# Weight preparation of the feed-forward phase: a new interleaved order for the turn, LoRA-add and split tasks, with separate LoRA-B buffers per weight

A Trainium2 kernel in raw Bass, reviewed for correctness before it was run.

## The reference

~~~python
import numpy as np
import jax
import jax.numpy as jnp
def _softmax(x, axis=-1):
    return jax.nn.softmax(x, axis=axis)
def _gelu(x):
    return jax.nn.gelu(x, approximate=True)
def _silu(x):
    return jax.nn.silu(x)
def _sigmoid(x):
    return jax.nn.sigmoid(x)
def _layernorm(x, axis=-1, eps=1e-05):
    m = jnp.mean(x, axis=axis, keepdims=True)
    v = jnp.var(x, axis=axis, keepdims=True)
    return (x - m) / jnp.sqrt(v + eps)
def _scatter_add(tgt, idx, src, axis=0):
    return tgt.at[idx].add(src)
def _segment_sum(src, seg, n):
    return jax.ops.segment_sum(src, seg, n)
kernel_name = 'mk_decoder_postln_d1_seqx_r8_e6f4ec'
def setup_inputs(seed: int=0):
    np.random.seed(seed)
    _w = jnp.asarray
    def _rec_inputs():
        import jax
        import jax.numpy as jnp
        _rk = jax.random.key(seed)
        x = -0.0005207 + 1.001 * jax.random.normal(jax.random.fold_in(_rk, 1), (8, 100, 512), jnp.float32)
        _lenS = 100 - jax.random.randint(jax.random.fold_in(_rk, 7), (8,), 0, max(1, 100 // 4) + 1, jnp.int32)
        _lenS2 = 1444 - jax.random.randint(jax.random.fold_in(_rk, 8), (8,), 0, max(1, 1444 // 4) + 1, jnp.int32)
        _ctx_4096P = jax.random.normal(jax.random.fold_in(_rk, 11), (8, 16, 512), jnp.float32)
        _ctx_4096c = jax.random.dirichlet(jax.random.fold_in(_rk, 511), 0.3 * jnp.ones((16,), jnp.float32), (8, 1444))
        _ctx_4096t = jnp.einsum('bsk,bkd->bsd', _ctx_4096c, _ctx_4096P)
        _ctx_4096t = _ctx_4096t * jax.lax.rsqrt(jnp.mean(jnp.square(_ctx_4096t)) + 1e-12) * 0.953939
        ctx_4096 = -0.00010331 + 0.999899 * (_ctx_4096t + 0.3 * jax.random.normal(jax.random.fold_in(_rk, 611), (8, 1444, 512), jnp.float32))
        return (x, ctx_4096)
    x, ctx_4096 = _rec_inputs()
    def _L0_attn_setup():
        import jax, jax.numpy as jnp
        import numpy as np
        N_STATE = 64
        SEQ_L = 512
        BATCH, HCH = (16, 64)
        DT_MIN, DT_MAX = (0.001, 0.1)
        def _make_DPLR_HiPPO(N):
            P = np.sqrt(1 + 2 * np.arange(N))
            A = P[:, None] * P[None, :]
            A = np.tril(A) - np.diag(np.arange(N))
            nhippo = -A
            p = 0.5 * np.sqrt(2 * np.arange(1, N + 1) + 1.0)
            q = 2 * p
            S = nhippo + p[:, None] * q[None, :]
            Lambda, V = np.linalg.eig(S)
            Vc = V.conj().T
            p_t = Vc @ p
            q_t = Vc @ q.conj()
            return (Lambda, p_t, q_t, Vc)
        def _ri(z):
            return np.stack([z.real, z.imag], axis=-1).astype(np.float32)
        def _cplx(x_ri):
            return x_ri[..., 0] + 1j * x_ri[..., 1]
        def _s4_kernel(Lambda, p, q, B, Ct, step, L):
            Omega = jnp.exp(-2j * jnp.pi * (jnp.arange(L) / L))
            g = 2.0 / step * ((1.0 - Omega) / (1.0 + Omega))
            c = 2.0 / (1.0 + Omega)
            denom = g[:, None] - Lambda[None, :]
            cauchy = lambda v: (v[None, :] / denom).sum(-1)
            k00 = cauchy(Ct.conj() * B)
            k01 = cauchy(Ct.conj() * p)
            k10 = cauchy(q.conj() * B)
            k11 = cauchy(q.conj() * p)
            at_roots = c * (k00 - k01 * (1.0 / (1.0 + k11)) * k10)
            return jnp.fft.ifft(at_roots, L).real
        key = jax.random.key(seed)
        k_u, k_ct, k_b, k_d, k_ls = jax.random.split(key, 5)
        Lambda, p, q, Vc = _make_DPLR_HiPPO(N_STATE)
        u = jax.random.normal(k_u, (BATCH, HCH, SEQ_L), dtype=jnp.float32)
        Ct_ri = jax.random.normal(k_ct, (1, N_STATE, 2), dtype=jnp.float32) / np.sqrt(N_STATE)
        Bp = jax.random.normal(k_b, (N_STATE, 1), dtype=jnp.float32) / np.sqrt(N_STATE)
        D = jax.random.uniform(k_d, (1,), dtype=jnp.float32)
        log_step = jax.random.uniform(k_ls, (1,), dtype=jnp.float32, minval=np.log(DT_MIN), maxval=np.log(DT_MAX))
        return {'u': u, 'Lambda_ri': jnp.asarray(_ri(Lambda)), 'p_ri': jnp.asarray(_ri(p)), 'q_ri': jnp.asarray(_ri(q)), 'Vc_ri': jnp.asarray(_ri(Vc)), 'Ct_ri': Ct_ri, 'Bp': Bp, 'D': D, 'log_step': log_step}
    _L0_attn_all = _L0_attn_setup()
    _L0_attn_in = {k: v for k, v in _L0_attn_all.items() if k in ('Lambda_ri', 'p_ri', 'q_ri', 'Vc_ri', 'Ct_ri', 'Bp', 'D', 'log_step')}
    del _L0_attn_all
    def _L0_xattn_setup():
        import jax, jax.numpy as jnp
        import numpy as np
        import math
        HIDDEN = 512
        N_HEADS = 32
        HEAD_DIM = 128
        N_KV_HEADS = 4
        N_GROUPS = N_HEADS // N_KV_HEADS
        key = jax.random.key(seed)
        ks = jax.random.split(key, 6)
        B, NL, S = (8, 64, 512)
        latents = jax.random.normal(ks[0], (B, NL, HIDDEN), dtype=jnp.float32)
        context = jax.random.normal(ks[1], (B, S, HIDDEN), dtype=jnp.float32)
        scale = 1.0 / math.sqrt(HIDDEN)
        Wq = jax.random.normal(ks[2], (HIDDEN, N_HEADS * HEAD_DIM), dtype=jnp.float32) * scale
        Wk = jax.random.normal(ks[3], (HIDDEN, N_KV_HEADS * HEAD_DIM), dtype=jnp.float32) * scale
        Wv = jax.random.normal(ks[4], (HIDDEN, N_KV_HEADS * HEAD_DIM), dtype=jnp.float32) * scale
        Wo = jax.random.normal(ks[5], (N_HEADS * HEAD_DIM, HIDDEN), dtype=jnp.float32) * scale
        return {'latents': latents, 'context': context, 'Wq': Wq, 'Wk': Wk, 'Wv': Wv, 'Wo': Wo}
    _L0_xattn_all = _L0_xattn_setup()
    _L0_xattn_in = {k: v for k, v in _L0_xattn_all.items() if k in ('Wq', 'Wk', 'Wv', 'Wo')}
    del _L0_xattn_all
    def _L0_ffn_setup():
        import jax, jax.numpy as jnp
        import numpy as np
        DIM = 512
        HID = 1376
        R = 16
        SCALING = 32.0 / 16.0
        def _lora_linear(x, w, a, b):
            base = jnp.einsum('bsd,od->bso', x, w)
            low = jnp.einsum('bsr,or->bso', jnp.einsum('bsd,rd->bsr', x, a), b)
            return base + low * SCALING
        key = jax.random.key(seed)
        ks = jax.random.split(key, 10)
        s_in = 1.0 / np.sqrt(DIM)
        s_hid = 1.0 / np.sqrt(HID)
        return {'x': jax.random.normal(ks[0], (4, 256, DIM), jnp.float32), 'w1': jax.random.normal(ks[1], (HID, DIM), jnp.float32) * s_in, 'w3': jax.random.normal(ks[2], (HID, DIM), jnp.float32) * s_in, 'w2': jax.random.normal(ks[3], (DIM, HID), jnp.float32) * s_hid, 'lora_A1': jax.random.normal(ks[4], (R, DIM), jnp.float32) * s_in, 'lora_B1': jax.random.normal(ks[5], (HID, R), jnp.float32) * 0.02, 'lora_A3': jax.random.normal(ks[6], (R, DIM), jnp.float32) * s_in, 'lora_B3': jax.random.normal(ks[7], (HID, R), jnp.float32) * 0.02, 'lora_A2': jax.random.normal(ks[8], (R, HID), jnp.float32) * s_hid, 'lora_B2': jax.random.normal(ks[9], (DIM, R), jnp.float32) * 0.02}
    _L0_ffn_all = _L0_ffn_setup()
    _L0_ffn_in = {k: v for k, v in _L0_ffn_all.items() if k in ('w1', 'w3', 'w2', 'lora_A1', 'lora_B1', 'lora_A3', 'lora_B3', 'lora_A2', 'lora_B2')}
    del _L0_ffn_all
    return {'x': x, 'ctx_4096': ctx_4096, 'L0_attn_Lambda_ri': _L0_attn_in['Lambda_ri'], 'L0_attn_p_ri': _L0_attn_in['p_ri'], 'L0_attn_q_ri': _L0_attn_in['q_ri'], 'L0_attn_Vc_ri': _L0_attn_in['Vc_ri'], 'L0_attn_Ct_ri': _L0_attn_in['Ct_ri'], 'L0_attn_Bp': _L0_attn_in['Bp'], 'L0_attn_D': _L0_attn_in['D'], 'L0_attn_log_step': _L0_attn_in['log_step'], 'L0_xattn_Wq': _L0_xattn_in['Wq'], 'L0_xattn_Wk': _L0_xattn_in['Wk'], 'L0_xattn_Wv': _L0_xattn_in['Wv'], 'L0_xattn_Wo': _L0_xattn_in['Wo'], 'L0_ffn_w1': _L0_ffn_in['w1'], 'L0_ffn_w3': _L0_ffn_in['w3'], 'L0_ffn_w2': _L0_ffn_in['w2'], 'L0_ffn_lora_A1': _L0_ffn_in['lora_A1'], 'L0_ffn_lora_B1': _L0_ffn_in['lora_B1'], 'L0_ffn_lora_A3': _L0_ffn_in['lora_A3'], 'L0_ffn_lora_B3': _L0_ffn_in['lora_B3'], 'L0_ffn_lora_A2': _L0_ffn_in['lora_A2'], 'L0_ffn_lora_B2': _L0_ffn_in['lora_B2']}
def reference(x, ctx_4096, L0_attn_Lambda_ri, L0_attn_p_ri, L0_attn_q_ri, L0_attn_Vc_ri, L0_attn_Ct_ri, L0_attn_Bp, L0_attn_D, L0_attn_log_step, L0_xattn_Wq, L0_xattn_Wk, L0_xattn_Wv, L0_xattn_Wo, L0_ffn_w1, L0_ffn_w3, L0_ffn_w2, L0_ffn_lora_A1, L0_ffn_lora_B1, L0_ffn_lora_A3, L0_ffn_lora_B3, L0_ffn_lora_A2, L0_ffn_lora_B2):
    import jax
    import jax.numpy as jnp
    def _L0_attn_ref(u, Lambda_ri, p_ri, q_ri, Vc_ri, Ct_ri, Bp, D, log_step):
        import jax, jax.numpy as jnp
        import numpy as np
        N_STATE = 64
        SEQ_L = 512
        BATCH, HCH = (16, 64)
        DT_MIN, DT_MAX = (0.001, 0.1)
        def _make_DPLR_HiPPO(N):
            P = np.sqrt(1 + 2 * np.arange(N))
            A = P[:, None] * P[None, :]
            A = np.tril(A) - np.diag(np.arange(N))
            nhippo = -A
            p = 0.5 * np.sqrt(2 * np.arange(1, N + 1) + 1.0)
            q = 2 * p
            S = nhippo + p[:, None] * q[None, :]
            Lambda, V = np.linalg.eig(S)
            Vc = V.conj().T
            p_t = Vc @ p
            q_t = Vc @ q.conj()
            return (Lambda, p_t, q_t, Vc)
        def _ri(z):
            return np.stack([z.real, z.imag], axis=-1).astype(np.float32)
        def _cplx(x_ri):
            return x_ri[..., 0] + 1j * x_ri[..., 1]
        def _s4_kernel(Lambda, p, q, B, Ct, step, L):
            Omega = jnp.exp(-2j * jnp.pi * (jnp.arange(L) / L))
            g = 2.0 / step * ((1.0 - Omega) / (1.0 + Omega))
            c = 2.0 / (1.0 + Omega)
            denom = g[:, None] - Lambda[None, :]
            cauchy = lambda v: (v[None, :] / denom).sum(-1)
            k00 = cauchy(Ct.conj() * B)
            k01 = cauchy(Ct.conj() * p)
            k10 = cauchy(q.conj() * B)
            k11 = cauchy(q.conj() * p)
            at_roots = c * (k00 - k01 * (1.0 / (1.0 + k11)) * k10)
            return jnp.fft.ifft(at_roots, L).real
        L = u.shape[-1]
        Lambda = _cplx(Lambda_ri)
        p = _cplx(p_ri)
        q = _cplx(q_ri)
        Vc = _cplx(Vc_ri)
        Ct = _cplx(Ct_ri).reshape(-1)
        B = (Vc @ Bp.astype(Vc.dtype)).reshape(-1)
        step = jnp.exp(log_step)[0]
        K = _s4_kernel(Lambda, p, q, B, Ct, step, L).astype(u.dtype)
        n = 2 * L
        y = jnp.fft.irfft(jnp.fft.rfft(u, n=n) * jnp.fft.rfft(K, n=n), n=n)[..., :L]
        return y + D[0] * u
    def _L0_xattn_ref(latents, context, Wq, Wk, Wv, Wo):
        import jax, jax.numpy as jnp
        import numpy as np
        import math
        HIDDEN = 512
        N_HEADS = 32
        HEAD_DIM = 128
        N_KV_HEADS = 4
        N_GROUPS = N_HEADS // N_KV_HEADS
        b, q_len, _ = latents.shape
        kv_len = q_len + context.shape[1]
        hidden_states = jnp.concatenate([context, latents], axis=1)
        q = (latents @ Wq).reshape(b, q_len, N_KV_HEADS, N_GROUPS, HEAD_DIM)
        k = (hidden_states @ Wk).reshape(b, kv_len, N_KV_HEADS, HEAD_DIM)
        v = (hidden_states @ Wv).reshape(b, kv_len, N_KV_HEADS, HEAD_DIM)
        scale = 1.0 / math.sqrt(HEAD_DIM)
        scores = jnp.einsum('bqhgd,bkhd->bhgqk', q, k) * scale
        attn = jax.nn.softmax(scores.astype(jnp.float32), axis=-1).astype(q.dtype)
        out = jnp.einsum('bhgqk,bkhd->bqhgd', attn, v)
        out = out.reshape(b, q_len, N_HEADS * HEAD_DIM)
        return out @ Wo
    def _L0_ffn_ref(x, w1, w3, w2, lora_A1, lora_B1, lora_A3, lora_B3, lora_A2, lora_B2):
        import jax, jax.numpy as jnp
        import numpy as np
        DIM = 512
        HID = 1376
        R = 16
        SCALING = 32.0 / 16.0
        def _lora_linear(x, w, a, b):
            base = jnp.einsum('bsd,od->bso', x, w)
            low = jnp.einsum('bsr,or->bso', jnp.einsum('bsd,rd->bsr', x, a), b)
            return base + low * SCALING
        h1 = _lora_linear(x, w1, lora_A1, lora_B1)
        h3 = _lora_linear(x, w3, lora_A3, lora_B3)
        g = jax.nn.silu(h1) * h3
        return _lora_linear(g, w2, lora_A2, lora_B2)
    x = _layernorm(x + _L0_attn_ref(x, L0_attn_Lambda_ri, L0_attn_p_ri, L0_attn_q_ri, L0_attn_Vc_ri, L0_attn_Ct_ri, L0_attn_Bp, L0_attn_D, L0_attn_log_step), axis=-1)
    x = _layernorm(x + _L0_xattn_ref(x, ctx_4096, L0_xattn_Wq, L0_xattn_Wk, L0_xattn_Wv, L0_xattn_Wo), axis=-1)
    x = _layernorm(x + _L0_ffn_ref(x, L0_ffn_w1, L0_ffn_w3, L0_ffn_w2, L0_ffn_lora_A1, L0_ffn_lora_B1, L0_ffn_lora_A3, L0_ffn_lora_B3, L0_ffn_lora_A2, L0_ffn_lora_B2), axis=-1)
    return x
_drawn_inputs = setup_inputs
def setup_inputs(seed=0):
    import zlib
    import numpy as np
    out = dict(_drawn_inputs(seed))
    spreads = {}
    factors = {'L0_attn_Lambda_ri': 8.0,
     'L0_attn_p_ri': 8.0,
     'L0_attn_q_ri': 8.0,
     'L0_attn_Vc_ri': 8.0,
     'L0_attn_Ct_ri': 8.0,
     'L0_attn_Bp': 8.0}
    for name, (base, spread) in spreads.items():
        noise = np.random.default_rng([zlib.crc32(name.encode()), seed]).standard_normal(out[name].shape)
        drawn = base * np.exp(spread * noise) if base else spread * noise
        out[name] = jnp.asarray(drawn.astype(out[name].dtype))
    for name, factor in factors.items():
        out[name] = (out[name] * factor).astype(out[name].dtype)
    return out
~~~

## The kernel before

This version passed the check below.

Parts that the change does not touch are left out, as marked.

~~~python
import math
from contextlib import ExitStack
import numpy as np
import concourse.bass as bass
from concourse import mybir
FP32 = mybir.dt.float32
FP16 = mybir.dt.float16
BF16 = mybir.dt.bfloat16
ALU = mybir.AluOpType
ACT = mybir.ActivationFunctionType
AX = mybir.AxisListType
B, TOK, DM = 8, 100, 512
NTOK = B * TOK
CTX = 1444
KEYS = CTX + TOK
NH, NKV, HD = 32, 4, 128
G = NH // NKV
HID, RANK = 1376, 16
NST = 64
KC = DM // 128
EPS = 1e-5
LORA = 2.0
NCH = -(-KEYS // 128)
LASTK = KEYS - 128 * (NCH - 1)
NCT = -(-CTX // 128)
KT_N = KEYS // 4
GQ = G * TOK
HALF = GQ // 2
TH = NTOK // 2
SX = 32.0
SW = 512.0
SQ = 32.0
SP_LOG2 = 13
SO = 256.0
SG = 64.0
SR = 1024.0
# ... lines 37 to 57 left out
HB = B // 2
MAKE_AND_TURN = [("make", b) for b in range(HB + 2)] + [("turn", 0), ("make", HB + 2), ("turn", 1), ("make", HB + 3)] + \
                [("turn", b) for b in range(2, B)]
def s4_and_queries(nc, dram):
    with ExitStack() as ctx:
        sb = lambda n, s, d=FP32: ctx.enter_context(nc.sbuf_tensor(n, s, d))
        sem = lambda n: ctx.enter_context(nc.semaphore(n))
# ... lines 65 to 92 left out
        ring = ctx.enter_context(nc.psum_tensor("a_ring", [128, 2, 2, 512], FP32))
        pmisc = ctx.enter_context(nc.psum_tensor("a_misc", [128, 4, 512], FP32))
# ... lines 95 to 111 left out
        def q_schedule(eng, split, evac):
            def group(j, last=False):
                split(j, 1)
                for h in range(4):
# ... lines 116 to 129 left out
        def _(sp):
# ... lines 131 to 152 left out
            for part in range(2):
                sp.dma_start(dram["x1t_d"][part], x1t[:, part]).then_inc(stores[part], 16)
            def group(j, last=False):
                for tl in range(2):
                    if not last:
# ... lines 158 to 171 left out
        def _(dve):
            link = split_chain(dve, s["dve_chain"])
            V = nc.vector
# ... lines 175 to 273 left out
        def _(act):
            A = nc.scalar
# ... lines 276 to 284 left out
            def split_hi(j, tl):
                act.wait_ge(wq_in[tl], 16 * j + 16)
                A.mul(wq16[:, tl, 0], wq32[:, tl], SW).then_inc(s["wsplit_hi"], 1)
            split_hi(0, 0)
            for half in range(2):
# ... lines 290 to 303 left out
        def _(pe):
            T = nc.tensor
# ... lines 306 to 363 left out
PARTS = ((0, 0), (0, 1), (1, 0))
NTASK0 = NCT + NCH + 4
def batch_tasks(has_next):
# ... lines 367 to 372 left out
    return [k1 + [tt[0], vv[0], tt[1], tt[2], vv[1], tt[3], tt[4], tt[5]],
            k2[0:3] + [vv[2], k2[3], tt[6], tt[7], vv[3], tt[8], tt[9], vv[4], tt[10], tt[11]],
            k3[0:3] + vv[5:6] + k3[3:4] + vv[6:9],
            k4[0:3] + vv[9:10] + k4[3:4] + vv[10:13]]
def pair_plan(last):
    plan, n = [], 0
    for bb in range(2):
# ... lines 380 to 383 left out
PLAN, NTASK = pair_plan(False)
PLAN_LAST, _ = pair_plan(True)
AHEAD = 2
SPREAD = 9
LAG = 4
SERVE = 4
BEFORE = 5
# ... lines 391 to 399 left out
POOL_LOW = (5, 9)
# ... lines 401 to 404 left out
def attention(nc, dram):
    with ExitStack() as ctx:
        sb = lambda n, s, d=FP32: ctx.enter_context(nc.sbuf_tensor(n, s, d))
        sem = lambda n: ctx.enter_context(nc.semaphore(n))
# ... lines 409 to 425 left out
        pair = ctx.enter_context(nc.psum_tensor("pair", [128, 2, 2, 512], FP32))
        pv = ctx.enter_context(nc.psum_tensor("pv", [128, 2, 512], FP32))
        misc = ctx.enter_context(nc.psum_tensor("misc", [128, 2, 512], FP32))
# ... lines 429 to 436 left out
        cn_in = (s["cn0"], s["cn1"], s["cn2"])
        def p_part(part, c, r0, r1, c0, c1):
            return pp[r0:r1, c, GQ * part + c0:GQ * part + c1]
        def two(ap):
# ... lines 441 to 464 left out
        def _(sp):
# ... lines 466 to 495 left out
            def store(it, st):
                sp.wait_ge(s["o_lo"], 8 * it + st + 1)
                for part in range(2):
                    sp.dma_start(dram["o_d"][part, st % 4, bass.ds(2 * it + st // 4, 1), :, :].rearrange("o p n -> (o p) n"),
                                 ost[:, st % 2, part, :]).then_inc(outs[st % 2], 16)
            def body(it, plan, last):
                for st in range(8):
                    bb, h, gs = st // 4, st % 4, 8 * it + st
# ... lines 504 to 529 left out
        def _(pe):
            T = nc.tensor
# ... lines 532 to 553 left out
            def scores_chunk(gs, par, c):
# ... lines 555 to 563 left out
                mm.then_inc(s["s_mm"], 1)
            def broadcast(cols, banks):
                for g in range(G):
                    for part in range(2):
# ... lines 568 to 573 left out
            for n, task in enumerate(prologue_tasks):
# ... lines 575 to 578 left out
                elif kind == "V":
                    waits.append((s["task_lo"], i + 1 if i < NCT else NCT))
                    if i == 0:
                        waits.append((s["w_lo"], 2))
# ... lines 583 to 590 left out
            do_task(PLAN[0][0][0], 0, NTASK0, 0, 1)
            def body(it, plan, last):
                base = NTASK0 + NTASK * it
                for st in range(8):
# ... lines 595 to 638 left out
                    for c in range(NCH):
                        by_pool, count = low_count(gs, c)
                        pe.wait_ge(s["p_lo_pool" if by_pool else "p_lo"], count)
                        r = ch_rows(c)
                        for vp, pt in PARTS:
# ... lines 644 to 649 left out
                        if not final:
# ... lines 651 to 653 left out
                            if c == 0 or keys_task > (128 * c - 1) // KT_N:
                                pe.wait_ge(s["task_lo"], base + next(n for t, n in tasks if t[0] == "K" and t[3] == keys_task) + 1)
                            scores_chunk(gs + 1, nst % 2, c)
                        for k in inside.get(c, ()):
# ... lines 658 to 675 left out
        def _(act):
            A = nc.scalar
            def hi(task, n, idx, bpar, hpar):
                act.wait_ge(s["task_mm"], idx + 1)
                A.mul(task_dst(task, bpar, hpar, 0), task_bank(task, n), task_scale(task)).then_inc(s["task_hi"], 1)
            def copy_scores(gs, c):
                act.wait_ge(s["s_mm"], NCH * gs + c + 1)
                r = ch_rows(c)
                A.copy(two(sc[0:r, c, :]), pair[0:r, c % 2, :, 0:HALF]).then_inc(s["s_copied"], 1)
            for w in range(2):
                act.wait_ge(s[("wk_in", "wv_in")[w]], 16)
                A.mul((wk16, wv16)[w][:, 0], w32[:, w], SW).then_inc(s["w_hi"], 1)
            for n, task in enumerate(prologue_tasks):
                hi(task, n - NTASK0, n, 0, 0)
# ... lines 690 to 692 left out
            act.wait_ge(s["const_set"], 3)
            def body(it, plan, last):
                base = NTASK0 + NTASK * it
                for st in range(8):
# ... lines 697 to 715 left out
                    for c in range(NCH):
                        r = ch_rows(c)
                        act.wait_ge(s["sub_done"], NCH * gs + c + 1)
                        if c >= 4:
                            by_pool, count = low_count(gs, c - 4)
                            act.wait_ge(s["p_lo_pool" if by_pool else "p_lo"], count)
                            act.wait_ge(s["acc_done"], (NCH - 1) * gs + max(1, c - 4))
                        A.activation(p32[0:r, c % 4, :], sc[0:r, c, :], ACT.Exp, bias=ebias[0:r, :],
                                     scale=1.0 / (SQ * SQ * math.sqrt(HD))).then_inc(s["exp_done"], 1)
# ... lines 725 to 736 left out
                    act.wait_ge(s["pv_mm"], gs + 1)
                    A.mul(two(o32[:]), pv[:, :, 0:HALF], SO / (2.0 ** SP_LOG2 * SQ * SR)).then_inc(s["o_copied"], 1)
                    nst = st + 1
                    if not final:
# ... lines 741 to 751 left out
        def _(dve):
            V = nc.vector
# ... lines 754 to 757 left out
            def running_max(gs, c):
                r = ch_rows(c)
                dve.wait_ge(s["s_copied"], NCH * gs + c + 1)
                if c >= 2:
                    dve.wait_ge(s["rm_done"], (NCH - 1) * gs + c - 1)
                V.tensor_tensor(rm[0:r, :], sc[0:r, 0, :] if c == 1 else rm[0:r, :], sc[0:r, c, :], ALU.max).then_inc(s["rm_done"], 1)
            V.memset(ebias[:], SP_LOG2 * math.log(2.0)).then_inc(s["const_set"], 1)
            V.memset(ones[:], 2.0 ** -SP_LOG2).then_inc(s["const_set"], 1)
# ... lines 766 to 768 left out
            for w in range(2):
                dve.wait_ge(s["w_hi"], w + 1)
                w16 = (wk16, wv16)[w]
                V.scalar_tensor_tensor(w16[:, 1].rearrange("p c n -> p (c n)"), w32[:, w].rearrange("p c n -> p (c n)"), SW,
                                       w16[:, 0].rearrange("p c n -> p (c n)"), ALU.mult, ALU.subtract).then_inc(s["w_lo"], 1)
            for n, task in enumerate(prologue_tasks):
# ... lines 775 to 777 left out
            lo(PLAN[0][0][0], 0, NTASK0, 0, 1)
            def body(it, plan, last):
                base = NTASK0 + NTASK * it
                for st in range(8):
                    gs = 8 * it + st
                    final = last and st == 7
                    def side(k, tasks, nst):
                        task, n = tasks[k]
# ... lines 786 to 805 left out
                    dve.wait_ge(s["max_mm"], gs + 1)
                    V.tensor_reduce(m32[:], pair[0:TOK, 1, :, :].rearrange("p a (g k) -> p (a g) k", k=128), AX.X, ALU.max).then_inc(s["max_step"], 1)
                    dve.wait_ge(s["max_step"], 2 * gs + 1)
                    V.tensor_copy(mh[:], m32[:]).then_inc(s["max_step"], 1)
                    dve.wait_ge(s["max_step"], 2 * gs + 2)
                    V.tensor_tensor(ml[:], m32[:], mh[:], ALU.subtract).then_inc(s["m_done"], 1)
                    if st > 0:
                        reciprocals(gs - 1)
                    if len(tasks) > 1:
                        side(1, tasks, st)
                    dve.wait_ge(s["mb_copied"], gs + 1)
                    for c in range(AHEAD):
                        subtract(c)
                    for c in range(NCH):
                        if c + AHEAD < NCH:
                            subtract(c + AHEAD)
                        if c >= 1 and c - 1 not in POOL_LOW:
                            p_low(c - 1)
                        for k in serve.get(c, ()):
                            side(k, tasks, st)
                        if c == 0 and st > 0:
                            normalise(gs - 1)
                        if not final and c - LAG - 1 >= 1:
                            running_max(gs + 1, c - LAG - 1)
                    p_low(NCH - 1)
                    if not final:
                        for c in range(max(1, NCH - LAG - 1), NCH):
                            running_max(gs + 1, c)
                    nst = st + 1
                    if not final:
                        if nst < 8:
                            if plan[nst]:
                                side(0, plan[nst], nst)
                        else:
                            lo(PLAN[0][0][0], NTASK, base + NTASK, 0, 1)
                    if st == 7:
                        reciprocals(gs)
                        normalise(gs)
            with dve.Fori(0, B // 2 - 1) as it:
                body(it, PLAN, False)
            body(B // 2 - 1, PLAN_LAST, True)
        @block.gpsimd
        def _(pool):
            P = nc.gpsimd
# ... lines 850 to 852 left out
            def body(it):
                for st in range(8):
                    gs = 8 * it + st
                    for c in range(1, NCH):
                        r = ch_rows(c)
                        pool.wait_ge(s["exp_done"], NCH * gs + c + 1)
                        r = ch_rows(c)
                        if c >= 2:
                            pool.wait_ge(s["acc_done"], (NCH - 1) * gs + c - 1)
                        P.tensor_tensor(acc[0:r, :], p32[0:r, 0, :] if c == 1 else acc[0:r, :], p32[0:r, c % 4, :], ALU.add).then_inc(s["acc_done"], 1)
                        if c in POOL_LOW:
                            pool.wait_ge(s["p_hi"], NCH * gs + c + 1)
                            P.tensor_tensor(p_part(1, c, 0, r, 0, GQ), p32[0:r, c % 4, :], p_part(0, c, 0, r, 0, GQ), ALU.subtract).then_inc(s["p_lo_pool"], 1)
                        if c == 4 and st > 0:
                            output_low(it, st - 1)
                output_low(it, 7)
            with pool.Fori(0, B // 2) as it:
                body(it)
HT = -(-HID // 128)
HCUTS = ((0, 512), (512, 1024), (1024, HID))
STK = 96
def h_rows(t):
    return min(128, HID - 128 * t)
def prep_tasks():
    tasks = []
    for w in range(2):
        tasks += [("B", w, i) for i in range(3)]
        for t in range(HT + 1):
            tasks += [("E", w, t)] * (t < HT) + [("X", w, t - 1)] * (t >= 1)
    tasks += [("B", 2, 0)] + [("E", 2, (t, i)) for t in range(KC) for i in range(len(HCUTS))]
    tasks += [("X", 2, t) for t in range(HT)]
    return tasks
PREP = prep_tasks()
GH = G // 2
def ffn_phase(nc, dram):
    with ExitStack() as ctx:
        sb = lambda n, s, d=FP32: ctx.enter_context(nc.sbuf_tensor(n, s, d))
        sem = lambda n: ctx.enter_context(nc.semaphore(n))
        ident = sb("c_ident", [128, 128])
        zrow = sb("zrow", [1, 512], FP16)
        w13t = sb("w13t", [128, 2, 2, KC, HID], FP16)
        w2t = sb("w2t", [128, 2, HT, DM], FP16)
        rows = sb("rows_c", [128, B * DM])
        xr = rows[0:TOK, :].rearrange("p (b n) -> p b n", b=B)
        cols = sb("cols_c", [128, 2 * KC * NTOK], FP16)
        xt16 = cols[:].rearrange("p (l c n) -> p l c n", l=2, c=KC)
        o_n, wo_n = B * GQ, GH * DM
        natural = max(2 * HT * DM + KC * HID + HID, o_n + wo_n + 2 * G * DM + KC * NTOK)
        region = sb("region", [128, natural + o_n + wo_n])
        flat16 = region[:].bitcast(FP16)
        def take(at, n):
            return region[:, at:at + n]
        wn13 = take(0, 2 * HT * DM).rearrange("p (w t n) -> p w t n", w=2, t=HT)
        wn2 = take(2 * HT * DM, KC * HID).rearrange("p (t n) -> p t n", t=KC)
        la2 = region[0:STK, 2 * HT * DM + KC * HID:2 * HT * DM + KC * HID + HID]
        la13 = sb("la13", [STK, 2, DM])
        b3_n, b1_n = 3 * HT * STK, 3 * HT * RANK
        bn3 = rows[:, 0:b3_n].rearrange("p (w t n) -> p w t n", w=3, t=HT)
        bn = rows[:, b3_n:b3_n + b1_n].rearrange("p (w t n) -> p w t n", w=3, t=HT)
        a13s = cols[0:STK, 0:2 * DM].rearrange("p (w n) -> p w n", w=2)
        a2s, bs = cols[0:STK, 2 * DM:2 * DM + HID], cols[0:STK, 2 * DM + HID:2 * DM + 2 * HID]
        o_at, wo_at = (natural, 0), (natural + o_n, o_n)
        o16 = [take(at, o_n).bitcast(FP16).rearrange("p (l b n) -> p l b n", l=2, b=B) for at in o_at]
        wo32 = [take(at, wo_n).rearrange("p (g n) -> p g n", g=GH) for at in wo_at]
        w0 = o_n + wo_n
        wo16 = take(w0, 2 * G * DM).bitcast(FP16).rearrange("p (s l g n) -> p s l g n", s=2, l=2, g=G)
        att = take(w0 + 2 * G * DM, KC * NTOK).rearrange("p (c n) -> p c n", c=KC)
        assert w0 + 2 * G * DM + KC * NTOK <= natural
        g16 = flat16[:, 0:2 * HT * NTOK].rearrange("p (l t n) -> p l t n", l=2, t=HT)
        a = HT * NTOK
        sg = region[:, a:a + 2 * NTOK].rearrange("p (s n) -> p s n", s=2)
        g32 = region[:, a + 2 * NTOK:a + 4 * NTOK].rearrange("p (s n) -> p s n", s=2)
        stats, mv, ve, std = sb("stats_c", [TOK, B, 6]), sb("mv_c", [TOK, 2 * B, 2]), sb("ve_c", [TOK, 2 * B]), sb("std_c", [TOK, 2 * B])
        rstd, tmp1 = sb("rstd_c", [TOK, 2 * B]), sb("tmp1_c", [TOK, 2 * B])
        ps = ctx.enter_context(nc.psum_tensor("ps_c", [128, 8, 512], FP32))
        names = ("w1_in", "w2_in", "w3_in", "w1_first", "w1_rest", "w3_first", "w3_rest", "id_in", "zeroed", "b_wide", "a_hi", "a_lo", "x1_in", "prep_mm", "prep_hi", "prep_done", "zrow_set", "wo_in0", "wo_in1",
                 "o_in0", "o_in1", "wo_hi", "wo_lo", "wo_mm", "proj_mm", "att_done", "turn_mm", "turn_used", "x2_done",
                 "x2T_mm", "x2T_hi", "x2T_done", "sqrt_in", "sqrt_out", "chain", "h_mm", "silu", "g_done", "g_hi", "g_lo",
                 "y_mm", "y_used", "y_done", "out_done")
        s = {n: sem("c_" + n) for n in names}
        w_in = (s["w1_in"], s["w3_in"], s["w2_in"])
        wf_in, wr_in = (s["w1_first"], s["w3_first"]), (s["w1_rest"], s["w3_rest"])
        wo_in, o_in = (s["wo_in0"], s["wo_in1"]), (s["o_in0"], s["o_in1"])
        NP = len(PREP)
        hi_count = [sum(t[0] in "BX" for t in PREP[:n + 1]) for n in range(NP)]
        def stacks(w):
            return (la13[:, w, :], a13s[:, w, :]) if w < 2 else (la2, a2s)
        def b_columns(w, i):
            return 512 * i, min(512 * i + 512, HID if w < 2 else DM)
        def x_operands(w, t):
            r = h_rows(t)
            if w < 2:
                return (lambda bank: bank.rearrange("p (c n) -> p c n", c=KC)[:, :, 0:r]), (lambda part: w13t[:, w, part, :, 128 * t:128 * t + r])
            return (lambda bank: bank[0:r, :]), (lambda part: w2t[0:r, part, t, :])
        block = ctx.enter_context(nc.Block())
        @block.sync
        def _(sp):
            sp.dma_start(ident[:], dram["ident"]).then_inc(s["id_in"], 16)
            full, first = 128 * (HT - 1), 4 * 128
            wparts = [("w1", "lb1", "la1"), ("w3", "lb3", "la3")]
            for w, (wn, ln, an) in enumerate(wparts):
                src, bsrc = dram[wn], dram[ln]
                sp.dma_start(wn13[:, w, 0:4, :], src[0:first].rearrange("(t p) n -> p t n", p=128)).then_inc(wf_in[w], 16)
                if w == 0:
                    sp.wait_ge(s["zeroed"], 3)
                sp.dma_start(bn[:, w, 0:HT - 1, :], bsrc[0:full].rearrange("(t p) n -> p t n", p=128)).then_inc(w_in[w], 16)
                sp.dma_start(bn[0:HID - full, w, HT - 1, :], bsrc[full:HID]).then_inc(w_in[w], 16)
                for k in range(3):
                    sp.dma_start(la13[32 * k:32 * k + RANK, w, :], dram[an]).then_inc(w_in[w], 16)
                sp.dma_start(wn13[:, w, 4:HT - 1, :], src[first:full].rearrange("(t p) n -> p t n", p=128)).then_inc(wr_in[w], 16)
                sp.dma_start(wn13[0:HID - full, w, HT - 1, :], src[full:HID]).then_inc(wr_in[w], 16)
            sp.dma_start(bn[:, 2, 0:KC, :], dram["lb2"].rearrange("(t p) n -> p t n", p=128)).then_inc(w_in[2], 16)
            for k in range(3):
# ... lines 966 to 974 left out
            load_o(0, 0)
            sp.wait_ge(s["prep_done"], NP)
            load_wo(1, 1)
            load_o(1, 1)
            sp.dma_start(xr, dram["x1_d"]).then_inc(s["x1_in"], 16)
            def body(j, last=False):
                for n in range(4):
                    if not (last and n >= 2):
                        sp.wait_ge(s["wo_lo"], 4 * j + n + 1)
                        load_wo(4 * j + n + 2, n % 2)
                if not last:
                    for sl in range(2):
                        sp.wait_ge(s["wo_mm"], 2 * j + sl + 1)
                        load_o(2 * j + 2 + sl, sl)
            body(0)
            body(1, last=True)
            for b in range(B):
                sp.wait_ge(s["y_done"], b + 1)
                sp.dma_start(dram["out"][b], xr[:, b, :]).then_inc(s["out_done"], 16)
            sp.wait_ge(s["out_done"], 16 * B)
        @block.tensor
        def _(pe):
            T = nc.tensor
            pe.wait_ge(s["id_in"], 16)
            last = {}
            for n, (kind, w, i) in enumerate(PREP):
                if n >= 8:
                    pe.wait_ge(s["prep_done"], n - 7)
                bank = ps[:, n % 8, :]
                if kind == "B":
                    if i == 0:
                        pe.wait_ge(s["b_wide"], 3 * w + 3)
                    for t in range(4 * i, min(4 * i + 4, HT if w < 2 else KC)):
                        r = h_rows(t) if w < 2 else 128
                        mm = T.transpose(bank[0:STK, 128 * (t % 4):128 * (t % 4) + r], bn3[0:r, w, t, :], ident[0:r, 0:r])
                elif kind == "E":
                    if ("E", w) not in last:
                        pe.wait_ge(s["prep_done"], last[("B", w)] + 1)
                        pe.wait_ge(s["a_lo"], w + 1)
                    if w < 2:
                        mm = T.matmul(bank[0:h_rows(i), :], bs[:, 128 * i:128 * i + h_rows(i)], a13s[:, w, :], start=True, stop=True)
                    else:
                        t, cut = i
                        c0, c1 = HCUTS[cut]
                        mm = T.matmul(bank[:, 0:c1 - c0], bs[:, 128 * t:128 * (t + 1)], a2s[:, c0:c1], start=True, stop=True)
                else:
                    r = h_rows(i)
                    if w < 2:
                        pe.wait_ge(s["prep_done"], PREP.index(("E", w, i)) + 1)
                        for c in range(KC):
                            mm = T.transpose(bank[:, 128 * c:128 * c + r], wn13[0:r, w, i, 128 * c:128 * (c + 1)], ident[0:r, 0:r])
                    else:
                        pe.wait_ge(s["prep_done"], last[("E", 2)] + 1)
                        for t in range(KC):
                            mm = T.transpose(bank[0:r, 128 * t:128 * (t + 1)], wn2[:, t, 128 * i:128 * i + r], ident[:])
                last[(kind, w)] = n
                mm.then_inc(s["prep_mm"], 1)
            pe.wait_ge(s["prep_done"], NP)
            pe.wait_ge(s["zrow_set"], 1)
            def edge(stop):
                for k in range(8):
                    mm = T.matmul(ps[:, k, 0:TH], zrow[:, 0:128], zrow[:, 0:TH], start=not stop, stop=stop)
                return mm
            edge(False)
            def body(j):
                for sl in range(2):
                    pe.wait_ge(o_in[sl], 32 * j + 32)
                    for g in range(G):
                        if g % GH == 0:
                            pe.wait_ge(s["wo_lo"], 4 * j + 2 * sl + g // GH + 1)
                        for m in range(KC):
                            for wp, op in PARTS:
                                for hf in range(2):
                                    mm = T.matmul(ps[:, 2 * m + hf, 0:TH], wo16[:, sl, wp, g, 128 * m:128 * (m + 1)],
                                                  o16[sl][:, op, 4 * hf:4 * hf + 4, TOK * g:TOK * (g + 1)], start=False, stop=False)
                    mm.then_inc(s["wo_mm"], 1)
            with pe.Fori(0, NKV // 2) as j:
                body(j)
            edge(True).then_inc(s["proj_mm"], 1)
            pe.wait_ge(s["att_done"], 2 * KC)
            def x2_turn(b):
# ... lines 1056 to 1070 left out
            pe.wait_ge(s["x2T_done"], B)
            for t in range(HT):
                r, k0 = h_rows(t), 4 * (t % 2)
                if t >= 2:
                    pe.wait_ge(s["g_done"], t - 1)
                for w in range(2):
                    for n, (wp, xp) in enumerate(PARTS):
                        for c in range(KC):
                            for hf in range(2):
                                mm = T.matmul(ps[0:r, k0 + 2 * w + hf, 0:TH], w13t[:, w, wp, c, 128 * t:128 * t + r],
                                              xt16[:, xp, c, TH * hf:TH * (hf + 1)], start=(n == 0 and c == 0), stop=(n == 2 and c == KC - 1))
                mm.then_inc(s["h_mm"], 1)
            pe.wait_ge(s["g_lo"], HT)
            for b in range(B):
                if b >= 2:
                    pe.wait_ge(s["y_used"], b - 1)
                for n, (gp, wp) in enumerate(PARTS):
                    for t in range(HT):
                        r = h_rows(t)
                        mm = T.matmul(ps[0:TOK, b % 2, :], g16[0:r, gp, t, TOK * b:TOK * (b + 1)], w2t[0:r, wp, t, :],
                                      start=(n == 0 and t == 0), stop=(n == 2 and t == HT - 1))
                mm.then_inc(s["y_mm"], 1)
        @block.scalar
        def _(act):
            A = nc.scalar
            for n, (kind, w, i) in enumerate(PREP):
                bank = ps[:, n % 8, :]
                if kind == "B":
                    if i == 0:
                        a32, a16 = stacks(w)
                        act.wait_ge(w_in[w], 80)
                        act.wait_ge(s["zeroed"], 3)
                        A.mul(a16, a32, SW).then_inc(s["a_hi"], 1)
                    c0, c1 = b_columns(w, i)
                    act.wait_ge(s["prep_mm"], n + 1)
                    A.mul(bs[:, c0:c1], bank[0:STK, 0:c1 - c0], SW).then_inc(s["prep_hi"], 1)
                elif kind == "X":
                    src, dst = x_operands(w, i)
                    act.wait_ge(s["prep_mm"], n + 1)
                    A.mul(dst(0), src(bank), SW).then_inc(s["prep_hi"], 1)
            act.wait_ge(s["prep_done"], NP)
            for half in range(2 * NKV):
                kv, st = half // 2, half % 2
                act.wait_ge(wo_in[st], 16 * kv + 16)
                if kv >= 2:
                    act.wait_ge(s["wo_mm"], kv - 1)
                A.mul(wo16[:, kv % 2, 0, GH * st:GH * (st + 1)], wo32[st], SW).then_inc(s["wo_hi"], 1)
            act.wait_ge(s["proj_mm"], 1)
            for k in range(2 * KC):
                A.mul(att[:, k // 2, TH * (k % 2):TH * (k % 2 + 1)], ps[:, k, 0:TH], 1.0 / (SO * SW)).then_inc(s["att_done"], 1)
            def x2t_hi(b):
                act.wait_ge(s["x2T_mm"], b + 1)
                A.mul(xt16[:, 0, :, b * TOK:(b + 1) * TOK],
                      ps[:, 2 + b % 2, :].rearrange("p (c n) -> p c n", c=KC)[:, :, 0:TOK], SX).then_inc(s["x2T_hi"], 1)
            for half in range(2):
                b0, b1 = HB * half, HB * (half + 1)
                act.wait_ge(s["sqrt_in"], half + 1)
                A.activation(std[:, b0:b1], ve[:, b0:b1], ACT.Sqrt).then_inc(s["sqrt_out"], 1)
                for b in range(b0, b1):
                    x2t_hi(b)
            def g_high(t):
                r = h_rows(t)
                act.wait_ge(s["g_done"], t + 1)
                A.copy(g16[0:r, 0, t, :], g32[0:r, t % 2, :]).then_inc(s["g_hi"], 1)
            for t in range(HT):
                r, k0 = h_rows(t), 4 * (t % 2)
                act.wait_ge(s["h_mm"], t + 1)
                A.activation(sg[0:r, t % 2, :].rearrange("p (a n) -> p a n", a=2), ps[0:r, k0:k0 + 2, 0:TH], ACT.Silu,
                             scale=1.0 / (SX * SW)).then_inc(s["silu"], 1)
                if t >= 1:
                    g_high(t - 1)
            g_high(HT - 1)
            for b in range(B):
                act.wait_ge(s["sqrt_in"], 2 + b + 1)
                A.activation(std[:, B + b:B + b + 1], ve[:, B + b:B + b + 1], ACT.Sqrt).then_inc(s["sqrt_out"], 1)
        @block.vector
        def _(dve):
            V = nc.vector
            link = split_chain(dve, s["chain"])
            V.memset(rows[:, 0:b3_n + b1_n], 0.0).then_inc(s["zeroed"], 1)
            V.memset(la13[:], 0.0).then_inc(s["zeroed"], 1)
            V.memset(la2, 0.0).then_inc(s["zeroed"], 1)
            V.memset(zrow[:], 0.0).then_inc(s["zrow_set"], 1)
            def widen(w):
                nt = HT if w < 2 else KC
                dve.wait_ge(w_in[w], 80)
                for k in range(3):
                    V.tensor_copy(bn3[:, w, 0:nt, 32 * k:32 * k + RANK], bn[:, w, 0:nt, :]).then_inc(s["b_wide"], 1)
            dve.wait_ge(s["zeroed"], 3)
            widen(0)
            for n, (kind, w, i) in enumerate(PREP):
                bank = ps[:, n % 8, :]
                if kind == "B":
                    if i == 0:
                        a32, a16 = stacks(w)
                        dve.wait_ge(s["a_hi"], w + 1)
                        V.scalar_tensor_tensor(a16[32:64, :], a32[32:64, :], SW, a16[32:64, :], ALU.mult, ALU.subtract).then_inc(s["a_lo"], 1)
                    c0, c1 = b_columns(w, i)
                    dve.wait_ge(s["prep_hi"], hi_count[n])
                    V.scalar_tensor_tensor(bs[64:STK, c0:c1], bank[64:STK, 0:c1 - c0], SW, bs[64:STK, c0:c1],
                                           ALU.mult, ALU.subtract).then_inc(s["prep_done"], 1)
                elif kind == "E":
                    dve.wait_ge(s["prep_mm"], n + 1)
                    if w < 2:
                        if i in (0, 4):
                            dve.wait_ge((wf_in, wr_in)[i // 4][w], (16, 32)[i // 4])
                        wn, pr = wn13[0:h_rows(i), w, i, :], bank[0:h_rows(i), :]
                    else:
                        c0, c1 = HCUTS[i[1]]
                        wn, pr = wn2[:, i[0], c0:c1], bank[:, 0:c1 - c0]
                    V.scalar_tensor_tensor(wn, pr, LORA / (SW * SW), wn, ALU.mult, ALU.add).then_inc(s["prep_done"], 1)
                    if i == 6 and w < 2:
                        widen(w + 1)
                else:
                    src, dst = x_operands(w, i)
                    dve.wait_ge(s["prep_hi"], hi_count[n])
                    V.scalar_tensor_tensor(dst(1), src(bank), SW, dst(0), ALU.mult, ALU.subtract).then_inc(s["prep_done"], 1)
            for half in range(2 * NKV):
                kv, st = half // 2, half % 2
                dve.wait_ge(s["wo_hi"], half + 1)
                V.scalar_tensor_tensor(wo16[:, kv % 2, 1, GH * st:GH * (st + 1)].rearrange("p g n -> p (g n)"),
                                       wo32[st].rearrange("p g n -> p (g n)"), SW,
                                       wo16[:, kv % 2, 0, GH * st:GH * (st + 1)].rearrange("p g n -> p (g n)"),
                                       ALU.mult, ALU.subtract).then_inc(s["wo_lo"], 1)
            def x2t_lo(b):
                dve.wait_ge(s["x2T_hi"], b + 1)
                V.scalar_tensor_tensor(xt16[:, 1, :, b * TOK:(b + 1) * TOK],
                                       ps[:, 2 + b % 2, :].rearrange("p (c n) -> p c n", c=KC)[:, :, 0:TOK], SX,
                                       xt16[:, 0, :, b * TOK:(b + 1) * TOK], ALU.mult, ALU.subtract).then_inc(s["x2T_done"], 1)
            def add_rows(b, ready, used, scale):
                dve.wait_ge(ready, b + 1)
                V.scalar_tensor_tensor(xr[:, b, :], ps[0:TOK, b % 2, :], scale, xr[:, b, :], ALU.mult, ALU.add).then_inc(used, 1)
                dve.wait_ge(used, b + 1)
            def deviations(n0, n1, n):
                reciprocal_deviations(nc, dve, s["sqrt_in"], s["sqrt_out"], link, mv[:, n0:n1, 1], ve[:, n0:n1],
                                      std[:, n0:n1], rstd[:, n0:n1], tmp1[:, n0:n1], n)
# ... lines 1207 to 1220 left out
            def g_low(t):
                r = h_rows(t)
                dve.wait_ge(s["g_hi"], t + 1)
                V.tensor_tensor(g16[0:r, 1, t, :], g32[0:r, t % 2, :], g16[0:r, 0, t, :], ALU.subtract).then_inc(s["g_lo"], 1)
            for t in range(HT):
                r, k0 = h_rows(t), 4 * (t % 2)
                dve.wait_ge(s["silu"], t + 1)
                if t >= 2:
                    dve.wait_ge(s["g_lo"], t - 1)
                V.scalar_tensor_tensor(g32[0:r, t % 2, :].rearrange("p (a n) -> p a n", a=2), ps[0:r, k0 + 2:k0 + 4, 0:TH],
                                       SG / (SX * SW), sg[0:r, t % 2, :].rearrange("p (a n) -> p a n", a=2),
                                       ALU.mult, ALU.mult).then_inc(s["g_done"], 1)
                if t >= 1:
                    g_low(t - 1)
            g_low(HT - 1)
            for b in range(B):
                if b == 0:
                    dve.wait_ge(s["x2_done"], B)
                add_rows(b, s["y_mm"], s["y_used"], 1.0 / (SG * SW))
                row_statistics(nc, link, xr[:, b, :], stats[:, b, :], mv[:, B + b, :])
                deviations(B + b, B + b + 1, 2 + b)
                normalise(b, B + b, s["y_done"])
def build(nc, dram):
    scratch = lambda n, s, d=FP32: nc.dram_tensor(n, s, d).ap()
# ... lines 1245 to 1252 left out
_INS = {"x": "x", "ctx_4096": "ctx", "L0_attn_Lambda_ri": "lam", "L0_attn_p_ri": "p", "L0_attn_q_ri": "q",
# ... lines 1254 to 1267 left out
def kernel(**inputs):
# ... lines 1269 to 1275 left out
    for short, a in given.items():
        a = _np.ascontiguousarray(a)
        arrays[f"in_{short}_dram"] = a
        dram[short] = nc.dram_tensor(f"in_{short}_dram", a.shape, _mybir.dt.from_np(a.dtype), kind="ExternalInput").ap()
    dram["out"] = nc.dram_tensor("out_0_dram", (B, TOK, DM), FP32, kind="ExternalOutput").ap()
# ... lines 1281 to 1284 left out
~~~

## The change

The preparation loop of `ffn_phase` folds each LoRA product into its weight ("E"), then transposes and splits the weight into fp16 high and low parts ("X"). The new `prep_tasks` runs one stream across all three weights: each split trails the adds by three places, and the next weight's B matrix is turned ("B") before the current weight is finished. This lets TensorE, ScalarE and VectorE overlap across weight boundaries. `bs` becomes three buffers so that turning the next B does not overwrite the one still in use, and `widen` moves earlier to feed the earlier turns.

~~~diff
--- before.py
+++ after.py
@@ -873,15 +873,16 @@
 STK = 96
 def h_rows(t):
     return min(128, HID - 128 * t)
 def prep_tasks():
-    tasks = []
-    for w in range(2):
-        tasks += [("B", w, i) for i in range(3)]
-        for t in range(HT + 1):
-            tasks += [("E", w, t)] * (t < HT) + [("X", w, t - 1)] * (t >= 1)
-    tasks += [("B", 2, 0)] + [("E", 2, (t, i)) for t in range(KC) for i in range(len(HCUTS))]
-    tasks += [("X", 2, t) for t in range(HT)]
+    turned = lambda w: [("B", w, i) for i in range(3 if w < 2 else 1)]
+    adds = [("E", w, t) for w in range(2) for t in range(HT)] + [("E", 2, (t, i)) for t in range(KC) for i in range(len(HCUTS))]
+    splits = [("X", w, t) for w in range(3) for t in range(HT)]
+    tasks, behind = turned(0), 3
+    for k in range(max(len(adds), len(splits) + behind)):
+        tasks += adds[k:k + 1] + (splits[k - behind:k - behind + 1] if k >= behind else [])
+        if adds[k:k + 1] and adds[k][0:1] + adds[k][2:] == ("E", 8):
+            tasks += turned(adds[k][1] + 1)
     return tasks
 PREP = prep_tasks()
 GH = G // 2
 def ffn_phase(nc, dram):
@@ -909,9 +910,11 @@
         b3_n, b1_n = 3 * HT * STK, 3 * HT * RANK
         bn3 = rows[:, 0:b3_n].rearrange("p (w t n) -> p w t n", w=3, t=HT)
         bn = rows[:, b3_n:b3_n + b1_n].rearrange("p (w t n) -> p w t n", w=3, t=HT)
         a13s = cols[0:STK, 0:2 * DM].rearrange("p (w n) -> p w n", w=2)
-        a2s, bs = cols[0:STK, 2 * DM:2 * DM + HID], cols[0:STK, 2 * DM + HID:2 * DM + 2 * HID]
+        a2s = cols[0:STK, 2 * DM:2 * DM + HID]
+        b_at = 2 * DM + HID
+        bs = [cols[0:STK, b_at + w * HID:b_at + w * HID + (HID if w < 2 else DM)] for w in range(3)]
         o_at, wo_at = (natural, 0), (natural + o_n, o_n)
         o16 = [take(at, o_n).bitcast(FP16).rearrange("p (l b n) -> p l b n", l=2, b=B) for at in o_at]
         wo32 = [take(at, wo_n).rearrange("p (g n) -> p g n", g=GH) for at in wo_at]
         w0 = o_n + wo_n
@@ -1011,21 +1014,21 @@
                     if ("E", w) not in last:
                         pe.wait_ge(s["prep_done"], last[("B", w)] + 1)
                         pe.wait_ge(s["a_lo"], w + 1)
                     if w < 2:
-                        mm = T.matmul(bank[0:h_rows(i), :], bs[:, 128 * i:128 * i + h_rows(i)], a13s[:, w, :], start=True, stop=True)
+                        mm = T.matmul(bank[0:h_rows(i), :], bs[w][:, 128 * i:128 * i + h_rows(i)], a13s[:, w, :], start=True, stop=True)
                     else:
                         t, cut = i
                         c0, c1 = HCUTS[cut]
-                        mm = T.matmul(bank[:, 0:c1 - c0], bs[:, 128 * t:128 * (t + 1)], a2s[:, c0:c1], start=True, stop=True)
+                        mm = T.matmul(bank[:, 0:c1 - c0], bs[w][:, 128 * t:128 * (t + 1)], a2s[:, c0:c1], start=True, stop=True)
                 else:
                     r = h_rows(i)
                     if w < 2:
                         pe.wait_ge(s["prep_done"], PREP.index(("E", w, i)) + 1)
                         for c in range(KC):
                             mm = T.transpose(bank[:, 128 * c:128 * c + r], wn13[0:r, w, i, 128 * c:128 * (c + 1)], ident[0:r, 0:r])
                     else:
-                        pe.wait_ge(s["prep_done"], last[("E", 2)] + 1)
+                        pe.wait_ge(s["prep_done"], max(last[("E", 2)], n - 8) + 1)
                         for t in range(KC):
                             mm = T.transpose(bank[0:r, 128 * t:128 * (t + 1)], wn2[:, t, 128 * i:128 * i + r], ident[:])
                 last[(kind, w)] = n
                 mm.then_inc(s["prep_mm"], 1)
@@ -1102,9 +1105,9 @@
                         act.wait_ge(s["zeroed"], 3)
                         A.mul(a16, a32, SW).then_inc(s["a_hi"], 1)
                     c0, c1 = b_columns(w, i)
                     act.wait_ge(s["prep_mm"], n + 1)
-                    A.mul(bs[:, c0:c1], bank[0:STK, 0:c1 - c0], SW).then_inc(s["prep_hi"], 1)
+                    A.mul(bs[w][:, c0:c1], bank[0:STK, 0:c1 - c0], SW).then_inc(s["prep_hi"], 1)
                 elif kind == "X":
                     src, dst = x_operands(w, i)
                     act.wait_ge(s["prep_mm"], n + 1)
                     A.mul(dst(0), src(bank), SW).then_inc(s["prep_hi"], 1)
@@ -1166,9 +1169,9 @@
                         dve.wait_ge(s["a_hi"], w + 1)
                         V.scalar_tensor_tensor(a16[32:64, :], a32[32:64, :], SW, a16[32:64, :], ALU.mult, ALU.subtract).then_inc(s["a_lo"], 1)
                     c0, c1 = b_columns(w, i)
                     dve.wait_ge(s["prep_hi"], hi_count[n])
-                    V.scalar_tensor_tensor(bs[64:STK, c0:c1], bank[64:STK, 0:c1 - c0], SW, bs[64:STK, c0:c1],
+                    V.scalar_tensor_tensor(bs[w][64:STK, c0:c1], bank[64:STK, 0:c1 - c0], SW, bs[w][64:STK, c0:c1],
                                            ALU.mult, ALU.subtract).then_inc(s["prep_done"], 1)
                 elif kind == "E":
                     dve.wait_ge(s["prep_mm"], n + 1)
                     if w < 2:
@@ -1178,9 +1181,9 @@
                     else:
                         c0, c1 = HCUTS[i[1]]
                         wn, pr = wn2[:, i[0], c0:c1], bank[:, 0:c1 - c0]
                     V.scalar_tensor_tensor(wn, pr, LORA / (SW * SW), wn, ALU.mult, ALU.add).then_inc(s["prep_done"], 1)
-                    if i == 6 and w < 2:
+                    if i == 4 and w < 2:
                         widen(w + 1)
                 else:
                     src, dst = x_operands(w, i)
                     dve.wait_ge(s["prep_hi"], hi_count[n])
~~~

## The check

The check is the build for the chip, then a run in the instruction-level simulator with its race detector on. The run must end, and the outputs must be finite and agree with the reference within bounds. The ways it can end:

A. it passes
B. a data race: two accesses to the same memory (SBUF, PSUM or DRAM) that nothing orders, a PSUM bank conflict among them
C. a semaphore race: a wait that different increments can meet, or an increment or clear that is not ordered with a wait and can change what the wait sees
D. deadlock or hang: instructions wait on each other for ever, whether the build finds the cycle, the simulator stops, or the run times out
E. NaN or inf turns up in an output or on the way
F. wrong values: finite, but they differ from the reference by more than the check allows
G. a read of memory that was never written or still holds another tile's data, or an access out of bounds
H. the build refuses the kernel: no space, an operand or instruction that the hardware rules do not allow, or a check of the builder such as low-precision accumulation
I. the chip stops the program with an error

## The review, before the run

**Task order.** `HT` is 11, so there are 34 adds, 33 splits and 7 turns, and NP = 74. Expanding the loop gives:
- B0 at n=0..2, E(0,0) at n=3, X(0,0) at n=7.
- B1 at n=18..20, E(1,0) at n=25, B2 at n=43.
- E(2,(0,0)) at n=48, E(2,(1,0)) at n=54, X(2,0) at n=55.
- E(2,(2,0)) at n=60, E(2,(3,0)) at n=66, E(2,(3,2)) at n=70, X(2,10) at n=73.

**Least trusted: the third weight's splits.** For w<2, X(w,t) reads only row tile t, which E(w,t) writes, so trailing by three is sound. For w=2 the layouts cross. An add covers row tile t and one column cut. A split reads one column block of all four row tiles: `for t in range(KC): ... wn2[:, t, 128 * i:128 * i + r]`. The adds run with t outermost, so cut 0 is complete only at n=66, yet X(2,0) sits at n=55.

The wait does not repair this. `max(last[("E", 2)], n - 8) + 1` uses `last` as filled so far while the code is emitted. At n=55 it is 54, so PE waits for 55 and proceeds. Under the old order all E2 tasks came first, so `last` was the final add.

X(2,i) is emitted with add k=25+i, and E(2,(t,c)) is add 22+3t+c. The split therefore sees the add only if 3t+c <= 3+i, with c=i//4:
- i=0,1,2 lack the LoRA term for t=2 and t=3.
- i=3..6 lack it for t=3.
- i=7..10 are complete.

So `w2t` lacks the LoRA term for hidden rows 0..383 of outputs 256..383, and for hidden rows 0..895 of outputs 384..511. The later adds change `wn2`, but nothing splits those blocks again.

**Size of the error.** The LoRA term has standard deviation about 2·4·0.02/√1376 ≈ 0.0043, against 0.027 for w2, or 16%. With g rms near 0.6, the y error is about 0.08 rms in the last 128 outputs and 0.05 in the 128 before. After the layernorm that is roughly 4% rms over the whole output, with much larger peaks. A kernel that carries fp16 high and low parts should face a far tighter bound.

**Could it be reported as a race first?** DVE's write in E(2,(2,0)) waits for `prep_mm` >= 61. PE raises that after X(2,0), X(2,1) and X(2,2), and matmuls complete in program order (the Trainium skill, "TensorE: Matmul & The Clock Gate"). E(2,(3,0)) and E(2,(3,1)) follow their early readers in the same way. The accesses are ordered, but in the wrong sequence. The early reads see loaded bytes: DVE passed `w_in[2]` >= 80 in `widen(2)` long before `prep_done` reached 55. The result is finite.

**Checked and safe.**
- `bs`: it spans columns 2400..3776, 3776..5152 and 5152..5664 of 6400, clear of `a13s` and `a2s`. E(0,9) and E(0,10) after B1 still read `bs[0]`.
- `b_wide`: `widen(1)` follows n=8 and B1 is n=18. `widen(2)` follows n=33 and B2 is n=43.
- PSUM banks: task n reuses the bank of n-8 after `prep_done` >= n-7. DVE is the last reader and itself waits for ScalarE through `hi_count[n]`.
- `hi_count`, `PREP.index` and NP are derived from the new list, so increments and waits agree.
- Some waits fall below values already passed (X(0,6) waits 15, then 13). These are harmless, since only DVE raises `prep_done`, in order.
- Deadlock: every wait points to a smaller n or, within the same n, from ScalarE or VectorE back to PE or from VectorE back to ScalarE, and the `a_hi`/`a_lo` exchange at each first B precedes its E tasks.
- `cols` and `region` are reused only after `prep_done` reaches NP.

Chances: A 3%, B 3%, C 1%, D 1%, E 0.5%, F 90%, G 0.5%, H 0.5%, I 0.5%.

Forecast: F.

## The result

The version gave wrong values.

~~~text
output 0 (8, 100, 512): relative error 4.388e-02 (under 2e-2 is asked for); farthest at (4, 96, 475): -0.2896168529987335 for -0.6999619007110596
~~~

## The repair

A later version passed the same check. Against the failing version:

~~~diff
--- before.py
+++ after.py
@@ -871,19 +871,19 @@
 HT = -(-HID // 128)
 HCUTS = ((0, 512), (512, 1024), (1024, HID))
 STK = 96
 def h_rows(t):
     return min(128, HID - 128 * t)
 def prep_tasks():
     turned = lambda w: [("B", w, i) for i in range(3 if w < 2 else 1)]
     adds = [("E", w, t) for w in range(2) for t in range(HT)] + [("E", 2, (t, i)) for t in range(KC) for i in range(len(HCUTS))]
     splits = [("X", w, t) for w in range(3) for t in range(HT)]
-    tasks, behind = turned(0), 3
+    tasks, behind = turned(0), len(KC * HCUTS)
     for k in range(max(len(adds), len(splits) + behind)):
         tasks += adds[k:k + 1] + (splits[k - behind:k - behind + 1] if k >= behind else [])
         if adds[k:k + 1] and adds[k][0:1] + adds[k][2:] == ("E", 8):
             tasks += turned(adds[k][1] + 1)
     return tasks
 PREP = prep_tasks()
 GH = G // 2
 def ffn_phase(nc, dram):
     with ExitStack() as ctx:
@@ -1021,19 +1021,19 @@
                         c0, c1 = HCUTS[cut]
                         mm = T.matmul(bank[:, 0:c1 - c0], bs[w][:, 128 * t:128 * (t + 1)], a2s[:, c0:c1], start=True, stop=True)
                 else:
                     r = h_rows(i)
                     if w < 2:
                         pe.wait_ge(s["prep_done"], PREP.index(("E", w, i)) + 1)
                         for c in range(KC):
                             mm = T.transpose(bank[:, 128 * c:128 * c + r], wn13[0:r, w, i, 128 * c:128 * (c + 1)], ident[0:r, 0:r])
                     else:
-                        pe.wait_ge(s["prep_done"], max(last[("E", 2)], n - 8) + 1)
+                        pe.wait_ge(s["prep_done"], last[("E", 2)] + 1)
                         for t in range(KC):
                             mm = T.transpose(bank[0:r, 128 * t:128 * (t + 1)], wn2[:, t, 128 * i:128 * i + r], ident[:])
                 last[(kind, w)] = n
                 mm.then_inc(s["prep_mm"], 1)
             pe.wait_ge(s["prep_done"], NP)
             pe.wait_ge(s["zrow_set"], 1)
             def edge(stop):
                 for k in range(8):
                     mm = T.matmul(ps[:, k, 0:TH], zrow[:, 0:128], zrow[:, 0:TH], start=not stop, stop=stop)
~~~

## Which parts matter

Each of these was run through the same check:

- only the part of the repair at lines 880 to 880 (from `tasks, behind = turned(0), 3`) of the failing version: passed the check
- only the part of the repair at lines 1030 to 1030 (from `pe.wait_ge(s["prep_done"], max(last[("E", 2)], n - 8) + 1)`) of the failing version: gave wrong values, as before

## Why

**The fault.** For the third weight, "E" (add) and "X" (split) tasks cut `wn2` in different directions. An add handles one row tile `t` and one column range from `HCUTS`: `wn, pr = wn2[:, i[0], c0:c1], bank[:, 0:c1 - c0]`. A split reads one 128-column block of all four row tiles: `wn2[:, t, 128 * i:128 * i + r]` inside `for t in range(KC):`. A split therefore needs four adds. For the first two weights, X(w,t) needs only E(w,t).

The new list holds every split back by a fixed distance, `tasks, behind = turned(0), 3`. E(2,(t,c)) is add number 22+3t+c. X(2,i) is split number 22+i, so it is emitted at k=25+i. It follows the add it needs only where 3t+c <= 3+i, with c=i//4:

- i=0..2 come before the adds of row tiles 2 and 3.
- i=3..6 come before the add of row tile 3.
- i=7..10 have all four.

In `PREP` this puts X(2,0) at n=55, E(2,(2,0)) at n=60 and E(2,(3,0)) at n=66.

**Why no wait saves it.** `last` is filled while the tasks are emitted. At n=55 `last[("E", 2)]` is 54 and n-8 is 47, so PE waits for `prep_done` 55 and transposes at once. In the old list every E2 task came before the first X2, so the same lookup gave the final add.

**How the message arises.** The later adds do update `wn2`, but those blocks are never split again. `w2t` thus holds plain w2, without the LoRA term, for hidden rows 0..383 of outputs 256..383 and hidden rows 0..895 of outputs 384..511. The values are finite. The accesses are also ordered: DVE's add at n=60 waits for `prep_mm` 61, which PE reaches only after its earlier transposes. No race is reported, and only the comparison fails, at 4.388e-02 against 2e-2. The farthest element, (4, 96, 475), has its column in 384..511, the range with the most missing terms.

**The repair.** `behind = len(KC * HCUTS)` repeats the 3-tuple four times, so the distance is 12, the number of E2 adds. X(2,0) is now emitted at k=34, after the last add at k=33. With that order, `last[("E", 2)]` is again the final add and the wait covers all twelve. This is a cure. The run with this line alone passed.

**The other line does nothing here.** In the failing order `last[("E", 2)]` exceeds n-8 at every X2 task; at n=73 it is 70 against 65. The `max` equals `last[("E", 2)]`, so removing it changes no wait, and that part alone gave wrong values as before. In the repaired order the last add is n=61, so n-8 wins only from n=70. The wait is then n-7, which `pe.wait_ge(s["prep_done"], n - 7)` has already made.

By the same inequality a distance of 9 would already put each X2 task after the adds it reads, since X(2,0), the tightest case, needs 9 <= behind; this was not run.

**Not settled.** No error per column is shown, so the exact set of affected blocks rests on the arithmetic. The changes to `bs` and `widen` remained in the passing version, so they are not at fault.

## On a chip

Yes: the same semaphores and queue order that fix the sequence in the simulator would make PE read the blocks of `wn2` before their adds on a chip as well, giving wrong finite outputs, and nothing in this fault would raise an error. This rests on the kernel's code, and on the Trainium skill's page "TensorE: Matmul & The Clock Gate", which says matmuls complete in program order; no chip run is shown.

## The review in hindsight

The review found the fault and chose the right letter. The deciding step was to compare what one split reads with what one add writes: "For w=2 the layouts cross." It then turned this into the condition 3t+c <= 3+i, and noticed that `last` holds only what has been emitted so far. The farthest column, 475, lies in the range it named as worst, and its estimate of "roughly 4% rms" is close to the reported 4.388e-02.

It also ruled out a race by counting: DVE's add at n=60 waits for `prep_mm` 61, after the early transposes. That separates F from B.

One statement did not hold. It said the kernel "should face a far tighter bound", inferring the tolerance from the fp16 high and low parts. The bound was 2e-2, so the failure margin was only about a factor of two. The forecast was right because the error still exceeded the real bound, but with a LoRA term less than half as large the same reasoning could have predicted a failure that the check would let through.

## What to carry to other kernels

When tasks are reordered into a stream with a fixed lag, work out for each kind of task which earlier tasks it reads. If the producer cuts a buffer along one axis and the consumer along another, the lag must span all the producers of each consumer block. Check also every wait whose target is looked up while the code is emitted (such as `last[...]`), because after a reorder it can name an earlier producer than before. A race detector does not object to a read that is properly ordered before the write it should have followed, so in this case, where the bytes read had been loaded, only the comparison of values in the check showed it.
